# A change to a kernel

A Trainium2 kernel in Tile. Each change is traced through the code before it is run; then its result is given, and at the end why.

## The reference

~~~python
import numpy as np
import jax
import jax.numpy as jnp
def _softmax(x, axis=-1):
    return jax.nn.softmax(x, axis=axis)
def _gelu(x):
    return jax.nn.gelu(x, approximate=True)
def _silu(x):
    return jax.nn.silu(x)
def _sigmoid(x):
    return jax.nn.sigmoid(x)
def _layernorm(x, axis=-1, eps=1e-05):
    m = jnp.mean(x, axis=axis, keepdims=True)
    v = jnp.var(x, axis=axis, keepdims=True)
    return (x - m) / jnp.sqrt(v + eps)
def _scatter_add(tgt, idx, src, axis=0):
    return tgt.at[idx].add(src)
def _segment_sum(src, seg, n):
    return jax.ops.segment_sum(src, seg, n)
kernel_name = 'mk_sandwich_d1_jaxref_r8_c21502'
def setup_inputs(seed: int=0):
    np.random.seed(seed)
    _w = jnp.asarray
    def _L0_attn_setup():
        import jax, jax.numpy as jnp
        import numpy as np
        Q_DIM = 512
        N_HEADS = 32
        HEAD_DIM = 128
        INNER = N_HEADS * HEAD_DIM
        EPS = 1e-06
        def rms_norm(x, w):
            xf = x.astype(jnp.float32)
            var = jnp.mean(xf * xf, axis=-1, keepdims=True)
            return (w.astype(jnp.float32) * xf * jax.lax.rsqrt(var + EPS)).astype(x.dtype)
        key = jax.random.key(seed)
        ks = jax.random.split(key, 12)
        s = 1.0 / np.sqrt(Q_DIM)
        return {'hidden_states': jax.random.normal(ks[0], (2, 256, Q_DIM), dtype=jnp.float32), 'Wq': jax.random.normal(ks[1], (Q_DIM, INNER), dtype=jnp.float32) * s, 'bq': jnp.zeros((INNER,), dtype=jnp.float32), 'Wk': jax.random.normal(ks[2], (Q_DIM, INNER), dtype=jnp.float32) * s, 'bk': jnp.zeros((INNER,), dtype=jnp.float32), 'Wv': jax.random.normal(ks[3], (Q_DIM, INNER), dtype=jnp.float32) * s, 'bv': jnp.zeros((INNER,), dtype=jnp.float32), 'Wo': jax.random.normal(ks[4], (INNER, Q_DIM), dtype=jnp.float32) * s, 'bo': jnp.zeros((Q_DIM,), dtype=jnp.float32), 'gq': jnp.ones((INNER,), dtype=jnp.float32), 'gk': jnp.ones((INNER,), dtype=jnp.float32)}
    _L0_attn_in = _L0_attn_setup()
    def _L0_ffn_setup():
        import jax, jax.numpy as jnp
        import numpy as np
        MAX_THRESHOLD = 1.0 / 8.0
        SCALING = 32.0 / 16.0
        key = jax.random.key(seed)
        ks = jax.random.split(key, 8)
        B_, S, D, O, E, R = (4, 256, 512, 512, 8, 16)
        sd = 1.0 / np.sqrt(D)
        return {'x': jax.random.normal(ks[0], (B_, S, D), jnp.float32), 'W_base': jax.random.normal(ks[1], (O, D), jnp.float32) * sd, 'b_base': jax.random.normal(ks[2], (O,), jnp.float32) * 0.01, 'W_gate': jax.random.normal(ks[3], (E, D), jnp.float32) * sd, 'W_thr': jax.random.normal(ks[4], (1, D), jnp.float32) * sd, 'b_thr': jax.random.normal(ks[5], (1,), jnp.float32) * 0.01, 'A': jax.random.normal(ks[6], (E, R, D), jnp.float32) * sd, 'B': jax.random.normal(ks[7], (O,), jnp.float32)[None, :, None] * jnp.zeros((E, O, R), jnp.float32) + jax.random.normal(jax.random.fold_in(key, 7), (E, O, R), jnp.float32) * (1.0 / np.sqrt(R))}
    _L0_ffn_in = _L0_ffn_setup()
    _d = {'L0_attn_hidden_states': _L0_attn_in['hidden_states'], 'L0_attn_Wq': _L0_attn_in['Wq'], 'L0_attn_bq': _L0_attn_in['bq'], 'L0_attn_Wk': _L0_attn_in['Wk'], 'L0_attn_bk': _L0_attn_in['bk'], 'L0_attn_Wv': _L0_attn_in['Wv'], 'L0_attn_bv': _L0_attn_in['bv'], 'L0_attn_Wo': _L0_attn_in['Wo'], 'L0_attn_bo': _L0_attn_in['bo'], 'L0_attn_gq': _L0_attn_in['gq'], 'L0_attn_gk': _L0_attn_in['gk'], 'L0_ffn_W_base': _L0_ffn_in['W_base'], 'L0_ffn_b_base': _L0_ffn_in['b_base'], 'L0_ffn_W_gate': _L0_ffn_in['W_gate'], 'L0_ffn_W_thr': _L0_ffn_in['W_thr'], 'L0_ffn_b_thr': _L0_ffn_in['b_thr'], 'L0_ffn_A': _L0_ffn_in['A'], 'L0_ffn_B': _L0_ffn_in['B']}
    _x0 = _d['L0_attn_hidden_states']
    _d['L0_attn_hidden_states'] = jax.random.normal(jax.random.fold_in(jax.random.key(seed), 1), (2, 512, 512), dtype=_x0.dtype)
    del _x0
    return _d
def reference(L0_attn_hidden_states, L0_attn_Wq, L0_attn_bq, L0_attn_Wk, L0_attn_bk, L0_attn_Wv, L0_attn_bv, L0_attn_Wo, L0_attn_bo, L0_attn_gq, L0_attn_gk, L0_ffn_W_base, L0_ffn_b_base, L0_ffn_W_gate, L0_ffn_W_thr, L0_ffn_b_thr, L0_ffn_A, L0_ffn_B):
    def _L0_attn_ref(hidden_states, Wq, bq, Wk, bk, Wv, bv, Wo, bo, gq, gk):
        import jax, jax.numpy as jnp
        import numpy as np
        Q_DIM = 512
        N_HEADS = 32
        HEAD_DIM = 128
        INNER = N_HEADS * HEAD_DIM
        EPS = 1e-06
        def rms_norm(x, w):
            xf = x.astype(jnp.float32)
            var = jnp.mean(xf * xf, axis=-1, keepdims=True)
            return (w.astype(jnp.float32) * xf * jax.lax.rsqrt(var + EPS)).astype(x.dtype)
        B, S, _ = hidden_states.shape
        q = hidden_states @ Wq + bq
        k = hidden_states @ Wk + bk
        v = hidden_states @ Wv + bv
        q = rms_norm(q, gq)
        k = rms_norm(k, gk)
        q = q.reshape(B, S, N_HEADS, HEAD_DIM).transpose(0, 2, 1, 3)
        k = k.reshape(B, S, N_HEADS, HEAD_DIM).transpose(0, 2, 1, 3)
        v = v.reshape(B, S, N_HEADS, HEAD_DIM).transpose(0, 2, 1, 3)
        scale = 1.0 / np.sqrt(HEAD_DIM)
        attn = jnp.einsum('bhqd,bhkd->bhqk', q.astype(jnp.float32), k.astype(jnp.float32)) * scale
        attn = jax.nn.softmax(attn, axis=-1)
        out = jnp.einsum('bhqk,bhkd->bhqd', attn, v.astype(jnp.float32))
        out = out.transpose(0, 2, 1, 3).reshape(B, S, INNER).astype(hidden_states.dtype)
        return out @ Wo + bo
    def _L0_ffn_ref(x, W_base, b_base, W_gate, W_thr, b_thr, A, B):
        import jax, jax.numpy as jnp
        import numpy as np
        MAX_THRESHOLD = 1.0 / 8.0
        SCALING = 32.0 / 16.0
        base = jnp.einsum('bsd,od->bso', x, W_base) + b_base
        D = x.shape[-1]
        xf = x.reshape(-1, D)
        gate_logits = jax.nn.softmax(xf @ W_gate.T, axis=-1)
        thresholds = jax.nn.sigmoid(xf @ W_thr.T + b_thr) * MAX_THRESHOLD
        adapted = gate_logits - thresholds
        selected = (adapted >= 0).astype(x.dtype)
        weights = adapted * selected
        wsum = jnp.sum(weights, axis=-1, keepdims=True)
        wsum = jnp.where(wsum == 0, jnp.ones_like(wsum), wsum)
        weights = weights / wsum
        h = jnp.einsum('nd,erd->ner', xf, A)
        moe = jnp.einsum('ner,ne,eor->no', h, weights, B) * SCALING
        out = base + moe.reshape(base.shape)
        return out
    x = L0_attn_hidden_states
    x = x + _layernorm(_L0_attn_ref(_layernorm(x, axis=-1), L0_attn_Wq, L0_attn_bq, L0_attn_Wk, L0_attn_bk, L0_attn_Wv, L0_attn_bv, L0_attn_Wo, L0_attn_bo, L0_attn_gq, L0_attn_gk), axis=-1)
    x = x + _layernorm(_L0_ffn_ref(_layernorm(x, axis=-1), L0_ffn_W_base, L0_ffn_b_base, L0_ffn_W_gate, L0_ffn_W_thr, L0_ffn_b_thr, L0_ffn_A, L0_ffn_B), axis=-1)
    return x
_drawn_inputs = setup_inputs
def setup_inputs(seed=0):
    import zlib
    import numpy as np
    out = dict(_drawn_inputs(seed))
    spreads = {'L0_attn_bq': (0.0, 0.1),
     'L0_attn_bk': (0.0, 0.8),
     'L0_attn_bv': (0.0, 0.1),
     'L0_attn_bo': (0.0, 0.1),
     'L0_attn_gq': (1.0, 0.2),
     'L0_attn_gk': (1.0, 0.2)}
    factors = {'L0_ffn_b_base': 8.0}
    for name, (base, spread) in spreads.items():
        noise = np.random.default_rng([zlib.crc32(name.encode()), seed]).standard_normal(out[name].shape)
        drawn = base * np.exp(spread * noise) if base else spread * noise
        out[name] = jnp.asarray(drawn.astype(out[name].dtype))
    for name, factor in factors.items():
        out[name] = (out[name] * factor).astype(out[name].dtype)
    return out
~~~

## The kernel

This version passes the check below. Parts that the changes do not touch are left out, as marked.

~~~python
from contextlib import ExitStack
import concourse.bass as bass
import concourse.tile as tile
from concourse import mybir
from concourse.bass import ts
from concourse.bass_isa import ReduceOp
from concourse.masks import make_identity
from concourse._compat import with_exitstack
F32 = mybir.dt.float32
AF = mybir.ActivationFunctionType
ALU = mybir.AluOpType
AX = mybir.AxisListType
P = 128
S = 512
D = 512
H = 32
INNER = H * P
NT = S // P
NK = D // P
GH = 4
E, R = 8, 16
ET = mybir.EngineType
IN_ORDER = {ET.PE, ET.DVE, ET.Activation, ET.Pool}
LN_EPS = 1e-5
RMS_EPS = 1e-6
@with_exitstack
def kernel_body(ctx: ExitStack, tc: tile.TileContext, x, wq, wk, wv, wo, vecs, rows, wbase, gates, bexp, out):
    nc = tc.nc
    B = x.shape[0]
    N = H * B
# ... lines 31 to 43 stand in the diff
    def tt(name):
        return tmp.tile([P, 512], F32, tag="tmp", name=name)
    def wide(name):
        return spool.tile([P, NT, 512], F32, tag="wide", name=name)
    turn_of = [0]
    def pt(name, tag=None):
        if tag is None:
            tag = ("ps", "aux")[turn_of[0] % 2]
            turn_of[0] += 1
        return psum.tile([P, 512], F32, tag=tag, name=name)
    def load_x(b, t, name):
        xt = xpool.tile([P, D], F32, tag="x", name=f"{name}{b}_{t}")
        nc.sync.dma_start(out=xt, in_=x[b, ts(t, P), :])
        return xt
    def load_w(src, name):
        w = wpool.tile([P, 4, 512], F32, tag="w", name=name)
        nc.sync.dma_start(out=w, in_=src.rearrange("(c p) f -> p c f", p=P))
        return w
    xs = [[load_x(b, t, "x") for t in range(NT)] for b in range(B)]
    wq0 = load_w(wq[:, ts(0, GH * P)], "w_q0")
    ident = const.tile([P, P], F32, tag="ident", name="ident")
    make_identity(nc, ident)
    ones = const.tile([P, P], F32, tag="ones", name="ones")
    nc.gpsimd.memset(ones, 1.0)
    epst = const.tile([P, 3], F32, tag="epst", name="epst")
    nc.gpsimd.memset(epst[:, 0:1], LN_EPS)
    nc.gpsimd.memset(epst[:, 1:2], RMS_EPS)
    nc.gpsimd.memset(epst[:, 2:3], P * RMS_EPS)
    vec = const.tile([P, 5, H], F32, tag="vec", name="vec")
    nc.sync.dma_start(out=vec, in_=vecs)
    bq, bk, bv = (vec[:, i, :] for i in range(3))
    row = const.tile([P, 2 * D + 1], F32, tag="row", name="row")
    nc.sync.dma_start(out=row, in_=rows.partition_broadcast(P))
    bo_b, bbase_b, bthr = row[:, 0:D], row[:, D : 2 * D], row[:, 2 * D : 2 * D + 1]
    nbthr = const.tile([P, 1], F32, tag="nbthr", name="nbthr")
    def norms(srcs, name):
        waiting = []
        def ready():
            i, mv, rs = waiting.pop(0)
            nc.vector.reciprocal(rs, rs)
            shift = small.tile([P, 1], F32, tag="shift", name=f"shift_{name}_{i}")
            nc.vector.scalar_tensor_tensor(shift, mv[:, 0:1], -1.0, rs, ALU.mult, ALU.mult)
            return i, rs, shift
        for i, src in enumerate(srcs):
            st = small.tile([P, 6], F32, tag="st", name=f"st_{name}_{i}")
            mv = small.tile([P, 2], F32, tag="mv", name=f"mv_{name}_{i}")
            nc.vector.bn_stats(st, src)
            nc.vector.bn_aggr(mv, st)
            rs = small.tile([P, 1], F32, tag="rs", name=f"rs_{name}_{i}")
            nc.scalar.activation(rs, mv[:, 1:2], AF.Sqrt, bias=epst[:, 0:1], scale=1.0)
            waiting.append((i, mv, rs))
            if i > 0:
                yield ready()
        yield ready()
    def norm_transposed(tiles, name, tag):
        n = wide(f"n_{name}")
        pss = [pt(f"nt_{name}_{c}", tag) for c in range(NK)]
        for i, rs, shift in norms(tiles, name):
            nc.scalar.activation(n[:, i, :], tiles[i], AF.Identity, bias=shift, scale=rs)
            for c in range(NK):
                nc.tensor.transpose(pss[c][:, ts(i, P)], n[:, i, ts(c, P)], ident)
        outs = []
        for c in range(NK):
            o = npool.tile([P, 512], F32, tag="nT", name=f"nT_{name}_{c}")
            if c % 2 == 0:
                nc.vector.tensor_copy(o, pss[c])
            else:
                nc.scalar.copy(o, pss[c])
            outs.append(o)
        return outs
    def token_sums(xTs):
        (b11, b21), (b12, b22) = ((xT[0:2], xT[2:4]) for xT in xTs)
        t1, t2, t3, t4 = (
            [xpool.tile([P, 512], F32, tag="x", name=f"t{i + 1}_{c}") for c in range(2)] for i in range(4)
        )
        for c in range(2):
            nc.vector.tensor_tensor(t1[c], b12[c], b11[c], ALU.subtract)
            nc.vector.tensor_tensor(t2[c], b22[c], t1[c], ALU.subtract)
            nc.vector.tensor_tensor(t3[c], b22[c], b12[c], ALU.subtract)
            nc.vector.tensor_tensor(t4[c], b21[c], t2[c], ALU.subtract)
        return [t1, t2, t3, t4]
    def weight_sums(w, name):
        a11, a12, a21, a22 = w[:, 0:2, 0:256], w[:, 2:4, 0:256], w[:, 0:2, 256:512], w[:, 2:4, 256:512]
        out = [vpool.tile([P, 2, 256], F32, tag="v", name=f"s{i + 1}_{name}") for i in range(4)]
        s1, s2, s3, s4 = out
        nc.gpsimd.tensor_tensor(s1, a21, a22, ALU.add)
        nc.gpsimd.tensor_tensor(s2, s1, a11, ALU.subtract)
# ... lines 131 to 137 stand in the diff
        for g in range(G):
            a11, a12, a22, s1, s2, s3, s4 = parts
            if g + 1 < G:
                w = load_w(w_src[:, ts(g + 1, GH * P)], f"w_{name}{g + 1}")
                parts = weight_sums(w, f"{name}{g + 1}")
            def product(i, a, x, j):
                ps = pt(f"p{i}_{name}{g}_{j}")
                for c in range(2):
                    nc.tensor.matmul(ps, a[:, c, ts(j, P)], x[c], start=(c == 0), stop=(c == 1))
                return ps
            def column(v, j):
                return v[:, g * GH + j : g * GH + j + 1]
            def tile_of(what, j):
                return opool.tile([P, 512], F32, tag="o", name=f"{what}_{name}{g}_{j}")
            def head(b, j):
                return pool.tile([P, 512], F32, tag=name, name=f"{name}{b}_{g * GH + j}")
            def keep_it(o, b, j):
                h = g * GH + j
                if b not in begun:
                    begun.add(b)
                    nc.scalar.activation(accs[b], o, AF.Square)
                else:
# ... lines 160 to 167 stand in the diff
            for j in two:
                ps = product(1, a11, xTs[0][0:2], j)
                nc.scalar.activation(u1[j], ps, AF.Identity, bias=column(bias, j), scale=1.0)
            for j in two:
                ps = product(2, a12, xTs[0][2:4], j)
                o = head(0, j)
                nc.vector.tensor_tensor(o, ps, u1[j], ALU.add)
                keep_it(o, 0, j)
            if len(xTs) < B:
# ... lines 177 to 201 stand in the diff
                nc.vector.tensor_tensor(o, ps, u2[j], ALU.add)
                keep_it(o, 1, j)
            yield g
    def attention():
        xTs = [norm_transposed(xs[0], "a0", "aux")]
        nc.vector.tensor_scalar(nbthr, bthr, -1.0, None, ALU.mult)
        gqk = const.tile([P, H], F32, tag="gqk", name="gqk")
        nc.vector.tensor_tensor(gqk, vec[:, 3, :], vec[:, 4, :], ALU.mult)
        same = const.tile([P, 4, 32], F32, tag="same", name="same")
        for i in range(4):
# ... lines 212 to 238 stand in the diff
                nc.tensor.matmul(ssk[:, t : t + 1], acck[b][:, ts(t, P)], ones[:, 0:1], start=True, stop=True)
            nc.scalar.activation(rks[b], ssk[:, 0:NT], AF.Sqrt, bias=epst[:, 2:3], scale=float(P) / INNER)
            nc.vector.reciprocal(rks[b], rks[b])
        vs, wos = {}, {}
# ... lines 243 to 310 stand in the diff
                nc.sync.dma_start(out=v, in_=keptv[b, g, t])
                vs[b, g, t] = v
        qs, kk = {}, {}
        def fetch(i):
            h, b = divmod(i, B)
# ... lines 316 to 326 stand in the diff
            s = wide(f"s{b}_{h}")
            for k in range(NT):
# ... lines 329 to 347 stand in the diff
            nc.vector.transpose(dT, d)
            part = small.tile([P, 16], F32, tag="part", name=f"part{i}")
            nc.vector.tensor_reduce(part, dT.rearrange("p (j r) -> p j r", r=32), AX.X, ALU.add)
            return part
        def reciprocals(i, part):
            psd = pt(f"psd{i}", "ps")
            nc.tensor.matmul(psd[:, 0:16], same.rearrange("p i c -> p (i c)"), part, start=True, stop=True)
            inv = small.tile([P, 16], F32, tag="inv", name=f"inv{i}")
            nc.vector.reciprocal(inv, psd[:, 0:16])
            r = tt(f"r{i}")
            nc.vector.transpose(
                r.rearrange("p (j c) -> p j c", c=32), inv.unsqueeze(2).to_broadcast([P, 16, 32])
            )
            return r
        def below_top(i):
            s, top = ss[i], ms[i]
            nc.vector.tensor_tensor(s, s, top.unsqueeze(1).to_broadcast([P, NT, 512]), ALU.subtract)
        def exponentials(i):
            nc.scalar.activation(ss[i], ss[i], AF.Exp)
        os = {}
        def weighted(i):
            h, b = divmod(i, B)
            g, j = divmod(h, GH)
            po = pt(f"o{b}_{h}", "aux")
            for k in range(NT):
                nc.tensor.matmul(po, vs[b, g, k][:, ts(j, P)], ss[i][:, k, :], start=(k == 0), stop=(k == NT - 1))
            return po
        def divided(i, po, r):
            h, b = divmod(i, B)
            o = opool.tile([P, 512], F32, tag="o", name=f"oh{b}_{h}")
# ... lines 378 to 384 stand in the diff
            for j in range(GH):
# ... lines 386 to 409 stand in the diff
                fetch(i + 3)
            if n == 2:
# ... lines 412 to 441 stand in the diff
        for add in adds:
            add()
        adds = [outward(NG - 1, NT + n, "aux") for n in range(NT)]
        for b in range(B):
            x2 = ys[b * NT : (b + 1) * NT]
            for _ in residual(again[b], x2, f"r{b}"):
                pass
            if b == 0:
                first = ffn(0, x2, wb, gate_sb, bexp_sb)
                next(first)
                for add in adds:
                    add()
                next(first)
            else:
                second = ffn(1, x2, wb, gate_sb, bexp_sb)
                for part in (second, first, first, second, second):
                    next(part)
                for _ in first:
                    pass
                for _ in second:
                    pass
    def residual(xts, ys, name):
        waiting = []
        def add():
            i, rs = waiting.pop(0)
            nc.vector.scalar_tensor_tensor(ys[i], ys[i], rs, xts[i], ALU.mult, ALU.add)
            return i
        for i, rs, shift in norms(ys, name):
            nc.scalar.activation(xts[i], xts[i], AF.Identity, bias=shift, scale=1.0)
            if waiting:
                yield add()
            waiting.append((i, rs))
        yield add()
    def ffn(b, xs, w, gate_sb, bexp_sb):
        xT = norm_transposed(xs, f"f{b}", "ps" if b == 0 else "aux")
        yield
        hs = wide(f"hs{b}")[:, :, 0 : E * R + E + 1]
        for t in range(NT):
            ps = pt(f"hg{b}_{t}", "aux")
            for c in range(NK):
                nc.tensor.matmul(
                    ps[:, 0 : E * R + E + 1], xT[c][:, ts(t, P)], gate_sb[:, c, :], start=(c == 0), stop=(c == NK - 1)
                )
            nc.scalar.copy(hs[:, t, :], ps[:, 0 : E * R + E + 1])
        pss = []
        for t in range(NT):
            ps = pt(f"f{b}_{t}", "ps")
            for c in range(NK):
                nc.tensor.matmul(ps, xT[c][:, ts(t, P)], w[:, c, :], start=(c == 0), stop=False)
            pss.append(ps)
        yield
        def sm(name, n=NT):
            return small.tile([P, n], F32, tag=name, name=f"{name}{b}", bufs=1)
        def per_token(v):
            return v.unsqueeze(2).to_broadcast([P, NT, E])
        gl = hs[:, :, E * R : E * R + E]
        mx = sm("gmx")
        nc.vector.tensor_reduce(mx, gl, AX.X, ALU.max)
        ew = small.tile([P, NT, E], F32, tag="ew", name=f"ew{b}", bufs=1)
        nc.vector.tensor_tensor(ew, gl, per_token(mx), ALU.subtract)
        nc.scalar.activation(ew, ew, AF.Exp)
        thr = sm("thr")
        nc.scalar.activation(thr, hs[:, :, E * R + E], AF.Exp, bias=nbthr, scale=-1.0)
        nc.vector.tensor_scalar(thr, thr, 8.0, 8.0, ALU.mult, ALU.add)
        nc.vector.reciprocal(thr, thr)
        se = sm("gse")
        nc.vector.tensor_reduce(se, ew, AX.X, ALU.add)
        nc.vector.reciprocal(se, se)
        nc.vector.tensor_tensor(ew, ew, per_token(se), ALU.mult)
        nc.vector.tensor_tensor(ew, ew, per_token(thr), ALU.subtract)
        nc.vector.tensor_scalar(ew, ew, 0.0, None, ALU.max)
        ws = sm("gws")
        nc.vector.tensor_reduce(ws, ew, AX.X, ALU.add)
        iz = sm("giz")
        nc.vector.tensor_scalar(iz, ws, 0.0, None, ALU.is_equal)
        nc.vector.tensor_tensor(ws, ws, iz, ALU.add)
        nc.vector.reciprocal(ws, ws)
        nc.vector.tensor_scalar(ws, ws, 2.0, None, ALU.mult)
        nc.vector.tensor_tensor(ew, ew, per_token(ws), ALU.mult)
        pst = pt(f"hT{b}", "aux")
        for t in range(NT):
            hw = tt(f"hw{b}_{t}")
            nc.vector.tensor_tensor(
                hw[:, 0 : E * R].rearrange("p (e r) -> p e r", r=R),
                hs[:, t, 0 : E * R].rearrange("p (e r) -> p e r", r=R),
                ew[:, t, :].unsqueeze(2).to_broadcast([P, E, R]),
                ALU.mult,
            )
            nc.tensor.transpose(pst[:, ts(t, P)], hw[:, 0:P], ident)
        yield
        hT = tt(f"hwT{b}")
        nc.scalar.copy(hT, pst)
        zs = []
        for t in range(NT):
            nc.tensor.matmul(pss[t], hT[:, ts(t, P)], bexp_sb, start=False, stop=True)
            z = vpool.tile([P, 512], F32, tag="v", name=f"z{b}_{t}")
            nc.vector.tensor_tensor(z, pss[t], bbase_b, ALU.add)
            zs.append(z)
        yield
        for t in residual(xs, zs, f"z{b}"):
            nc.sync.dma_start(out=out[b, ts(t, P), :], in_=zs[t])
# ... lines 543 to 548 left out
):
# ... lines 550 to 553 left out
    arrays = {
        "x": L0_attn_hidden_states,
        "wq": L0_attn_Wq,
        "wk": L0_attn_Wk,
        "wv": L0_attn_Wv,
        "wo": L0_attn_Wo,
        "vecs": np.stack([np.asarray(v).reshape(H, P).T for v in head_vectors], axis=1),
        "rows": np.concatenate([np.asarray(v).reshape(-1) for v in (L0_attn_bo, L0_ffn_b_base, L0_ffn_b_thr)]),
        "wbase": np.asarray(L0_ffn_W_base).T,
        "gates": np.concatenate(
            [np.asarray(L0_ffn_A).reshape(E * R, D), np.asarray(L0_ffn_W_gate), np.asarray(L0_ffn_W_thr)], axis=0
        ).T,
        "bexp": np.asarray(L0_ffn_B).transpose(0, 2, 1).reshape(E * R, D),
# ... lines 567 to 570 left out
    args = [nc.dram_tensor(k, v.shape, mybir.dt.from_np(v.dtype), kind="ExternalInput").ap() for k, v in arrays.items()]
    args.append(nc.dram_tensor("out", shape, F32, kind="ExternalOutput").ap())
# ... lines 573 to 576 left out
~~~

## The check

Each version is built for the chip and then run in the instruction-level simulator with its race detector on. The run must end, and the outputs must be finite and agree with the reference within bounds. A version can fail by a data race, a semaphore race, a deadlock, NaN or inf, wrong values, a read of memory that it has not written, or a refusal by the build. The simulator fills memory that was never written with NaN and refuses most reads of bytes that still belong to an earlier tile. Tile gives a tile its slot at its first write; tiles of one tag take their slots in the order in which the code first writes them, while other ready work may be reordered; a deadlock over slots is found when the kernel is built.

## Change 1, to the kernel above

~~~diff
--- before.py
+++ after.py
@@ -31,13 +31,16 @@
     const = ctx.enter_context(tc.tile_pool(name="const", bufs=1))
     xpool = ctx.enter_context(tc.tile_pool(name="xpool", bufs=B * NT))
     npool = ctx.enter_context(tc.tile_pool(name="npool", bufs=B * NK))
-    vpool = ctx.enter_context(tc.tile_pool(name="vpool", bufs=2 * B * NT))
+    ypool = ctx.enter_context(tc.tile_pool(name="ypool", bufs=B * NT))
+    upool = ctx.enter_context(tc.tile_pool(name="upool", bufs=7))
+    vpool = ctx.enter_context(tc.tile_pool(name="vpool", bufs=3 * NT))
     qpool = ctx.enter_context(tc.tile_pool(name="qpool", bufs=5))
     kpool = ctx.enter_context(tc.tile_pool(name="kpool", bufs=5))
-    opool = ctx.enter_context(tc.tile_pool(name="opool", bufs=GH * B + 8))
+    opool = ctx.enter_context(tc.tile_pool(name="opool", bufs=GH * B + 5))
     spool = ctx.enter_context(tc.tile_pool(name="spool", bufs=3))
     tmp = ctx.enter_context(tc.tile_pool(name="tmp", bufs=6))
-    wpool = ctx.enter_context(tc.tile_pool(name="wpool", bufs=4))
+    wpool = ctx.enter_context(tc.tile_pool(name="wpool", bufs=2))
+    hpool = ctx.enter_context(tc.tile_pool(name="hpool", bufs=3))
     small = ctx.enter_context(tc.tile_pool(name="small", bufs=4))
     psum = ctx.enter_context(tc.tile_pool(name="psum", bufs=4, space=bass.MemoryType.PSUM))
     dram = ctx.enter_context(tc.tile_pool(name="dram", bufs=1, space=bass.MemoryType.DRAM))
@@ -131,7 +134,7 @@
         nc.gpsimd.tensor_tensor(s3, a11, a21, ALU.subtract)
         nc.gpsimd.tensor_tensor(s4, a12, s2, ALU.subtract)
         return [a11, a12, a22] + out
-    def project(xTs, sums, w_src, bias, step, name, pool, keep, accs, w, gain=None):
+    def project(xTs, sums, w_src, bias, step, name, pool, keep, accs, w, between=lambda: None):
         G = H // GH
         begun = set()
         parts = weight_sums(w, f"{name}0")
@@ -160,8 +163,6 @@
                     sq = tt(f"sq_{name}{b}_{h}")
                     nc.scalar.activation(sq, o, AF.Square)
                     nc.gpsimd.tensor_tensor(accs[b], accs[b], sq, ALU.add)
-                if gain is not None:
-                    nc.scalar.activation(o, o, AF.Copy, scale=gain[:, h : h + 1])
                 nc.sync.dma_start(out=keep[b, h], in_=o)
             two = range(2)
             u1 = [tile_of("u1", j) for j in two]
@@ -177,25 +178,30 @@
                 xTs.append(norm_transposed(xs[1], "a1", "aux"))
                 sums.extend(token_sums(xTs))
             t1, t2, t3, t4 = sums
+            between()
             u2 = [tile_of("u2", j) for j in two]
             for j in two:
                 ps = product(6, s2, t2, j)
                 nc.vector.tensor_tensor(u2[j], ps, u1[j], ALU.add)
+            between()
             u3 = [tile_of("u3", j) for j in two]
             for j in two:
                 ps = product(7, s3, t3, j)
                 nc.vector.scalar_tensor_tensor(u3[j], ps, column(step, j), u2[j], ALU.add, ALU.add)
+            between()
             for j in two:
                 ps = product(4, a22, t4, j)
                 o = head(0, j + 2)
                 nc.vector.tensor_tensor(o, ps, u3[j], ALU.add)
                 keep_it(o, 0, j + 2)
+            between()
             for j in two:
                 ps = product(5, s1, t1, j)
                 o = head(1, j + 2)
                 nc.vector.tensor_tensor(o, ps, u3[j], ALU.add)
                 nc.vector.tensor_tensor(u2[j], ps, u2[j], ALU.add)
                 keep_it(o, 1, j + 2)
+            between()
             for j in two:
                 ps = product(3, s4, xTs[1][2:4], j)
                 o = head(1, j)
@@ -212,27 +218,56 @@
             rows32 = slice(32 * i, 32 * i + 32)
             for j in range(4):
                 nc.vector.tensor_copy(same[rows32, j, :], ident[rows32, rows32])
-        rqs = [const.tile([P, 512], F32, tag=f"rq{b}", name=f"rq{b}") for b in range(B)]
+        rqs = [ypool.tile([P, 512], F32, tag="y", name=f"rq{b}") for b in range(B)]
         rks = [const.tile([P, NT], F32, tag=f"rk{b}", name=f"rk{b}") for b in range(B)]
         keptq = dram.tile([B, H, P, 512], F32, tag="q", name="keptq")
         keptk = dram.tile([B, H, P, 512], F32, tag="k", name="keptk")
-        accq = [const.tile([P, 512], F32, tag=f"accq{b}", name=f"accq{b}") for b in range(B)]
-        acck = [const.tile([P, 512], F32, tag=f"acck{b}", name=f"acck{b}") for b in range(B)]
+        G = GH * B
+        NG = H // GH
+        accq = [ypool.tile([P, 512], F32, tag="y", name=f"accq{b}") for b in range(B)]
+        acck = [ypool.tile([P, 512], F32, tag="y", name=f"acck{b}") for b in range(B)]
         steps = const.tile([P, 2, H], F32, tag="steps", name="steps")
         for i in range(2):
             of, to = (v.rearrange("p (g j) -> p g j", j=GH) for v in (vec[:, i, :], steps[:, i, :]))
             nc.vector.tensor_tensor(to[:, :, 0:2], of[:, :, 2:4], of[:, :, 0:2], ALU.subtract)
+        keptw = dram.tile([NG // 2, 4, 2, P, 512], F32, tag="w", name="keptw")
+        wvq = wv.rearrange("(k c p) (q f) -> k c p q f", p=P, c=2, f=512)
+        def value_sums(p, c):
+            a11, a12, a21, a22 = ws = [kpool.tile([P, 512], F32, tag="k", name=f"a{i}_v{p}_{c}") for i in range(4)]
+            for w, (q, k) in zip(ws, ((0, 0), (0, 1), (1, 0), (1, 1))):
+                nc.sync.dma_start(out=w, in_=wvq[k, c, :, 2 * p + q, :])
+            s1, s3, s4 = a22, a21, a12
+            s2 = kpool.tile([P, 512], F32, tag="k", name=f"s2_v{p}_{c}")
+            nc.gpsimd.tensor_tensor(s1, a21, a22, ALU.add)
+            nc.gpsimd.tensor_tensor(s2, s1, a11, ALU.subtract)
+            nc.gpsimd.tensor_tensor(s3, a11, a21, ALU.subtract)
+            nc.gpsimd.tensor_tensor(s4, a12, s2, ALU.subtract)
+            for i, w in enumerate((s1, s2, s3, s4)):
+                nc.sync.dma_start(out=keptw[p, i, c], in_=w)
+        keptqs = dram.tile([B, H, P, 512], F32, tag="qs", name="keptqs")
+        def scaled(i):
+            h, b = divmod(i, B)
+            q = qpool.tile([P, 512], F32, tag="q", name=f"qr{b}_{h}")
+            nc.sync.dma_start(out=q, in_=keptq[b, h])
+            nc.vector.scalar_tensor_tensor(q, q, gqk[:, h : h + 1], rqs[b], ALU.mult, ALU.mult)
+            nc.sync.dma_start(out=keptqs[b, h], in_=q)
+        pending = []
+        def scale_some():
+            for _ in range(2):
+                if pending:
+                    scaled(pending.pop(0))
         sums4 = []
-        for _ in project(xTs, sums4, wq, bq, steps[:, 0, :], "q", qpool, keptq, accq, wq0, gqk):
-            pass
+        for g in project(xTs, sums4, wq, bq, steps[:, 0, :], "q", qpool, keptq, accq, wq0):
+            value_sums(g // 2, g % 2)
         wk0 = load_w(wk[:, ts(0, GH * P)], "w_k0")
-        for g in project(xTs, sums4, wk, bk, steps[:, 1, :], "k", kpool, keptk, acck, wk0):
+        for g in project(xTs, sums4, wk, bk, steps[:, 1, :], "k", kpool, keptk, acck, wk0, between=scale_some):
             if g == 0:
                 for b in range(B):
                     ssq = pt(f"ssq{b}")
                     nc.tensor.matmul(ssq, ones, accq[b], start=True, stop=True)
                     nc.scalar.activation(rqs[b], ssq, AF.Sqrt, bias=epst[:, 1:2], scale=1.0 / INNER)
                     nc.vector.reciprocal(rqs[b], rqs[b])
+                pending.extend(range(N))
         def key_scales(b):
             ssk = pt(f"ssk{b}")
             for t in range(NT):
@@ -243,68 +278,55 @@
         def load_wo(g):
             wos[g] = load_w(wo[ts(g, GH * P), :], f"wo{g}")
         keptv = dram.tile([B, H // GH, NT, P, 512], F32, tag="v", name="keptv")
-        def value_weights(p):
-            wa, wb = (load_w(wv[:, ts(2 * p + i, GH * P)], f"wv{2 * p + i}") for i in range(2))
-            a11, a12, a21, a22 = ([w[:, i + c, :] for c in range(2)] for w in (wa, wb) for i in (0, 2))
-            s1, s2, s3, s4 = (
-                [vpool.tile([P, 512], F32, tag="v", name=f"s{i + 1}_v{p}_{c}") for c in range(2)] for i in range(4)
-            )
-            for c in range(2):
-                nc.gpsimd.tensor_tensor(s1[c], a21[c], a22[c], ALU.add)
-                nc.gpsimd.tensor_tensor(s2[c], s1[c], a11[c], ALU.subtract)
-                nc.gpsimd.tensor_tensor(s3[c], a11[c], a21[c], ALU.subtract)
-                nc.gpsimd.tensor_tensor(s4[c], a12[c], s2[c], ALU.subtract)
-            return a11, a12, a22, s1, s2, s3, s4
         def values():
             t1, t2, t3, t4 = sums4
             (b11, b21), (_, b22) = ((xT[0:2], xT[2:4]) for xT in xTs)
-            parts = value_weights(0)
-            for p in range(H // GH // 2):
-                a11, a12, a22, s1, s2, s3, s4 = parts
-                for tiles in ((0, 1), (2, 3)):
-                    def product(i, a, x, t):
-                        ps = pt(f"v{i}_{p}_{t}")
-                        for c in range(2):
-                            nc.tensor.matmul(ps, x[c][:, ts(t, P)], a[c], start=(c == 0), stop=(c == 1))
-                        return ps
-                    def tile_of(what, t):
-                        return opool.tile([P, 512], F32, tag="o", name=f"{what}_v{p}_{t}")
-                    def keep(b, half, t, ps, u):
-                        o = tile_of(f"o{b}{half}", t)
-                        nc.vector.tensor_tensor(o, ps, u, ALU.add)
-                        nc.sync.dma_start(out=keptv[b, 2 * p + half, t], in_=o)
-                    u1, u2, u3 = {}, {}, {}
-                    for t in tiles:
-                        ps = product(1, a11, b11, t)
-                        u1[t] = tile_of("u1", t)
-                        nc.scalar.copy(u1[t], ps)
-                    yield
-                    for t in tiles:
-                        keep(0, 0, t, product(2, a12, b21, t), u1[t])
-                    yield
-                    for t in tiles:
-                        ps = product(6, s2, t2, t)
-                        u2[t] = tile_of("u2", t)
-                        nc.vector.tensor_tensor(u2[t], ps, u1[t], ALU.add)
-                    yield
-                    for t in tiles:
-                        ps = product(7, s3, t3, t)
-                        u3[t] = tile_of("u3", t)
-                        nc.vector.tensor_tensor(u3[t], ps, u2[t], ALU.add)
-                    yield
-                    for t in tiles:
-                        keep(0, 1, t, product(4, a22, t4, t), u3[t])
-                    yield
-                    for t in tiles:
-                        ps = product(5, s1, t1, t)
-                        keep(1, 1, t, ps, u3[t])
-                        nc.vector.tensor_tensor(u2[t], ps, u2[t], ALU.add)
-                    if tiles[0] > 0 and p + 1 < H // GH // 2:
-                        parts = value_weights(p + 1)
-                    yield
-                    for t in tiles:
-                        keep(1, 0, t, product(3, s4, b22, t), u2[t])
-                    yield
+            def weights(p, i):
+                w = hpool.tile([P, 2, 512], F32, tag="h", name=f"w{i}_v{p}")
+                if i in (1, 2, 4):
+                    q, k = ((0, 0), (0, 1), None, (1, 1))[i - 1]
+                    nc.sync.dma_start(out=w, in_=wvq[k, :, :, 2 * p + q, :].rearrange("c p f -> p c f"))
+                else:
+                    nc.sync.dma_start(out=w, in_=keptw[p, {5: 0, 6: 1, 7: 2, 3: 3}[i]].rearrange("c p f -> p c f"))
+                return w
+            order = ((1, b11), (2, b21), (6, t2), (7, t3), (4, t4), (5, t1), (3, b22))
+            todo = [(p, tiles, i, x) for p in range(NG // 2) for tiles in ((0, 1), (2, 3)) for i, x in order]
+            ws = [weights(p, i) for p, _, i, _ in todo[0:2]]
+            u1, u2, u3 = {}, {}, {}
+            for n, (p, tiles, i, x) in enumerate(todo):
+                w = ws.pop(0)
+                if n + 2 < len(todo):
+                    ws.append(weights(todo[n + 2][0], todo[n + 2][2]))
+                for t in tiles:
+                    ps = pt(f"v{i}_{p}_{t}", "aux")
+                    for c in range(2):
+                        nc.tensor.matmul(ps, x[c][:, ts(t, P)], w[:, c, :], start=(c == 0), stop=(c == 1))
+                    def tile_of(what):
+                        return upool.tile([P, 512], F32, tag="u", name=f"{what}_v{p}_{t}")
+                    def exits(i=i, p=p, t=t, ps=ps, tile_of=tile_of):
+                        def keep(b, half, u):
+                            o = tile_of(f"o{b}{half}")
+                            nc.vector.tensor_tensor(o, ps, u, ALU.add)
+                            nc.sync.dma_start(out=keptv[b, 2 * p + half, t], in_=o)
+                        if i == 1:
+                            u1[t] = tile_of("u1")
+                            nc.scalar.copy(u1[t], ps)
+                        elif i == 2:
+                            keep(0, 0, u1[t])
+                        elif i == 6:
+                            u2[t] = u1[t]
+                            nc.vector.tensor_tensor(u2[t], ps, u1[t], ALU.add)
+                        elif i == 7:
+                            u3[t] = tile_of("u3")
+                            nc.vector.tensor_tensor(u3[t], ps, u2[t], ALU.add)
+                        elif i == 4:
+                            keep(0, 1, u3[t])
+                        elif i == 5:
+                            keep(1, 1, u3[t])
+                            nc.vector.tensor_tensor(u2[t], ps, u2[t], ALU.add)
+                        else:
+                            keep(1, 0, u2[t])
+                    yield exits
         def fetch_v(b, g):
             for t in range(NT):
                 v = vpool.tile([P, 512], F32, tag="v", name=f"v{b}_{g}_{t}")
@@ -316,11 +338,8 @@
             k = kpool.tile([P, 512], F32, tag="k", name=f"kh{b}_{h}")
             nc.sync.dma_start(out=k, in_=keptk[b, h])
             q = qpool.tile([P, 512], F32, tag="q", name=f"qh{b}_{h}")
-            nc.sync.dma_start(out=q, in_=keptq[b, h])
+            nc.sync.dma_start(out=q, in_=keptqs[b, h])
             qs[i], kk[i] = q, k
-        def scaled(i):
-            h, b = divmod(i, B)
-            nc.gpsimd.tensor_tensor(qs[i], qs[i], rqs[b], ALU.mult)
         ss, ms = {}, {}
         def scores(i):
             h, b = divmod(i, B)
@@ -329,19 +348,23 @@
                 ps = pt(f"pss{b}_{h}_{k}", "ps")
                 nc.tensor.matmul(ps, kk[i][:, ts(k, P)], qs[i], start=True, stop=True)
                 nc.scalar.activation(s[:, k, :], ps, AF.Copy, scale=rks[b][:, k : k + 1])
-            m = tt(f"m{b}_{h}")
+            ss[i] = s
+        def top_of(i):
+            if i == N:
+                return
+            s = ss[i]
+            m = tt(f"m{i}")
             nc.vector.tensor_tensor(m, s[:, 0, :], s[:, 1, :], ALU.max)
             nc.vector.tensor_tensor(m, m, s[:, 2, :], ALU.max)
             nc.vector.tensor_tensor(m, m, s[:, 3, :], ALU.max)
-            top = tt(f"top{b}_{h}")
-            nc.gpsimd.partition_all_reduce(top, m, P, ReduceOp.max)
-            ss[i], ms[i] = s, top
+            ms[i] = tt(f"top{i}")
+            nc.gpsimd.partition_all_reduce(ms[i], m, P, ReduceOp.max)
         def sums(i):
             s = ss[i]
             d = tt(f"d{i}")
-            nc.gpsimd.tensor_tensor(d, s[:, 0, :], s[:, 1, :], ALU.add)
-            nc.gpsimd.tensor_tensor(d, d, s[:, 2, :], ALU.add)
-            nc.gpsimd.tensor_tensor(d, d, s[:, 3, :], ALU.add)
+            nc.vector.tensor_tensor(d, s[:, 0, :], s[:, 1, :], ALU.add)
+            nc.vector.tensor_tensor(d, d, s[:, 2, :], ALU.add)
+            nc.vector.tensor_tensor(d, d, s[:, 3, :], ALU.add)
             return d
         def turned(i, d):
             dT = tt(f"dT{i}")
@@ -378,7 +401,7 @@
             nc.vector.tensor_tensor(o, po, r, ALU.mult)
             nc.scalar.activation(o, o, AF.Identity, bias=bv[:, h : h + 1], scale=1.0)
             os[b, h] = o
-        ys = [xpool.tile([P, 512], F32, tag="x", name=f"y{n}") for n in range(B * NT)]
+        ys = [ypool.tile([P, 512], F32, tag="y", name=f"y{n}") for n in range(B * NT)]
         def outward(g, n, tag=None):
             b, t = divmod(n, NT)
             ps = pt(f"psy{b}_{g}_{t}", tag or "aux")
@@ -386,24 +409,21 @@
                 o = os[b, g * GH + j]
                 nc.tensor.matmul(ps, o[:, ts(t, P)], wos[g][:, j, :], start=(j == 0), stop=(j == GH - 1))
             return lambda: nc.vector.tensor_tensor(ys[n], ps, bo_b if g == 0 else ys[n], ALU.add)
-        G = GH * B
-        NG = H // GH
         v_steps = values()
-        steps_of_v, kept_back = 7 * 2 * NG // 2, 14
-        for n in range(steps_of_v - kept_back):
-            next(v_steps)
-            if n in (1, 2):
-                key_scales(n - 1)
-            if n == steps_of_v - kept_back - 6:
+        for n in range(28):
+            next(v_steps)()
+            if n in (2, 4):
+                key_scales(n // 2 - 1)
+            if n == 12:
                 for i in range(3):
                     fetch(i)
-                for i in range(2):
-                    scaled(i)
-            if n == steps_of_v - kept_back - 4:
+            if n == 18:
                 scores(0)
+                top_of(0)
         for b in range(B):
             fetch_v(b, 0)
-        po = d = None
+        left = 28 * (NG // 2 - 1)
+        po = None
         for i in range(N):
             g, n = divmod(i, G)
             if i + 3 < N:
@@ -412,30 +432,33 @@
                 load_wo(g)
             if n >= G - 2 and g + 1 < NG:
                 fetch_v(n - G + 2, g + 1)
-            if i + 2 < N:
-                scaled(i + 2)
+            part = turned(i - 1, sums(i - 1)) if i > 0 else None
             below_top(i)
             if i + 1 < N:
                 scores(i + 1)
             exponentials(i)
-            for _ in range(14 * (i + 1) // G - 14 * i // G if i < G else 0):
-                next(v_steps)
+            if i > 0:
+                divided(i - 1, po, reciprocals(i - 1, part))
+            exits = []
+            want = 28 * (i + 1) // G if i < G else 28 + 56 * (i + 1 - G) // (5 * G - 4)
+            while left and 84 - left < want:
+                exits.append(next(v_steps))
+                left -= 1
             adds = [outward(g - 1, n)] if g > 0 else []
-            part = turned(i - 1, d) if i > 0 else None
-            for add in adds:
-                add()
-            last, po = po, weighted(i)
-            if i > 0:
-                divided(i - 1, last, reciprocals(i - 1, part))
-            d = sums(i)
-        divided(N - 1, po, reciprocals(N - 1, turned(N - 1, d)))
+            top_of(i + 1)
+            for work in exits + adds:
+                work()
+            po = weighted(i)
+        divided(N - 1, po, reciprocals(N - 1, turned(N - 1, sums(N - 1))))
         again = [[kpool.tile([P, 512], F32, tag="k", name=f"xr{b}_{t}") for t in range(NT)] for b in range(B)]
         for b in range(B):
             for t in range(NT):
                 nc.sync.dma_start(out=again[b][t], in_=x[b, ts(t, P), :])
         wb = load_w(wbase, "wb")
-        we = wpool.tile([P, 4 * 512], F32, tag="w", name="we")
-        bexp_sb, gate_sb = we[:, 0:D], we[:, D : D + NK * (E * R + E + 1)].rearrange("p (c f) -> p c f", c=NK)
+        bexp_sb = hpool.tile([P, 2, 512], F32, tag="h", name="bexp_sb")[:, 0, :]
+        gate_sb = hpool.tile([P, 1024], F32, tag="h", name="gate_sb")[:, 0 : NK * (E * R + E + 1)].rearrange(
+            "p (c f) -> p c f", c=NK
+        )
         nc.sync.dma_start(out=gate_sb, in_=gates.rearrange("(c p) f -> p c f", p=P))
         nc.sync.dma_start(out=bexp_sb, in_=bexp)
         adds = [outward(NG - 1, n, "ps") for n in range(NT)]
~~~

### Trace

1. Hunks in order.
- Pools: new `ypool` (8), `upool` (7), `hpool` (3 of [P,2,512]); `vpool` 16→12, `opool` 16→13, `wpool` 4→2.
- `project`: `gain` removed, `between()` called at five places per group.
- `rqs`, `accq`, `acck` move to tag "y"; new `value_sums` (tag "k", DRAM `keptw`); new `scaled` (tag "q", DRAM `keptqs`); `pending` and `scale_some`.
- `values` rewritten: weights through tag "h", results through tag "u", PSUM tag "aux", one `yield exits` per tile.
- `fetch` reads `keptqs`; the old `scaled` is gone.
- `top_of` split from `scores`; `sums` moves to VectorE.
- `ys` moves to tag "y"; prologue and main loop reordered.
- `bexp_sb` and `gate_sb` move to tag "h".

2. SBUF space, KiB per partition, against the about 208 usable given by the Trainium skill's page "SBUF — State Buffer". Pools: x 16, n 16, y 16, u 14, v 24, q 10, k 10, o 26, s 24, tmp 12, w 16, h 12, total 196 KiB = 200,704 B. `const`: ident 512, ones 512, vec 640, row 4,100, same 512, steps 256, gqk 128, epst, nbthr and rks under 128 each, about 7.2 KB. `small` adds about 1.3 KB. Total about 209,000 B against about 212,800 B. The old version: 16+16+32+10+10+32+24+12+32 = 184 KiB, plus 12 KiB of `rq`/`accq`/`acck` in `const`, also 196 KiB. The new footprint equals the old one and fits.

3. Are all scaled queries written? `pending.extend(range(N))` runs after k group 0, with N = 64. `between()` fires 5 times per group and pops 2 each time. Groups 1 to 7 give 7×10 = 70 ≥ 64, so every `keptqs[b, h]` is written before `fetch`. Previously the gain came after the Square and `rqs` came later. Now `(q * gqk[:, h]) * rqs[b]` yields the same product, and `rqs` is written before `pending` fills. `project` allocates heads with `tag=name`, so tag "q" is free during the k pass.

4. `value_sums` slots and aliasing. Five "k" tiles in five slots, during the q pass, when `kpool` is otherwise idle. `s1=a21+a22` goes into a22, `s2=s1-a11` into a fresh tile, `s3=a11-a21` into a21 after s1 read it, and `s4=a12-s2` into a12. Each GpSimd operation stays on its own partitions. g = 0..7 gives p 0..3 and c 0..1, which fills `keptw`. The index `wvq[k, c, :, 2p+q]` is row (2k+c)·128+p and column block 2p+q; (q,k) = (0,1) is old `wa[:, 2+c]` = a12, and (1,0) is `wb[:, c]` = a21. In `weights`, i=1,2,4 map to a11, a12, a22, and 5,6,7,3 map to s1, s2, s3, s4, which matches the old products.

5. `wpool` with 2 slots: `load_w` for g+1 needs the slot of g−1, whose readers sit in the earlier group. `wo{g}` loads at n == 2 of group g, while `wo{g-2}` had its last reader in group g−1. `wb` takes the slot of `wo6`, last read in group 7. No cycle arises.

6. Count of value steps: 4×2×7×2 = 112 yields; 28 in the prologue, `left` = 84. For i<8, `want` = 3,7,10,14,17,21,24,28. For i≥8, `want` = 28+56(i−7)//36, which reaches 84 at i=43.
- p=0 finishes in the prologue, before `fetch_v(b, 0)` and `fetch_v(0,1)` at i=6.
- p=1 (groups 2,3) finishes at i=7, first fetched at i=14.
- p=2 needs 56: i=25 gives 28+56·18//36 = 56; group 4 is fetched at i=30,31.
- p=3 finishes at i=43; group 6 is fetched at i=46.
Every `keptv` read follows its write in program order.

7. Deferred `exits` and "aux" slots (4). Trip i=1 has 4 value products; each is written by TensorE before any exit is traced. Before them, `po` of i−1 is released by `divided(i-1)`, traced earlier in the trip. So 4 live tiles fit, and `weighted(i)` waits only for the first exit, traced before it. For g>0 there are at most 2 exits plus `psy`, 3 live tiles. `divided` needs `psd` from "ps"; the four score tiles are released by ScalarE copies that depend on nothing later. The default arguments `i=i, p=p, t=t, ps=ps` bind the per-tile values. `tile_of` closes over `p` and `t` late, but only for names. A trip's exits can repeat a name, such as `o00_v1_1`; whether the builder refuses that is not shown in the printed lines.

8. Tag "u" (7). Long-lived tiles per pair: u1[t0], u1[t1] (aliased as u2) and u3[t0], u3[t1], 4 in all; the `o` tiles are freed by their DMA. With `u2[t] = u1[t]`, the in-place add at i=6 follows `keep(0,0,u1[t])` on VectorE, and u1 is not needed afterwards. Tag "h" (3): w_n, w_{n+1}, w_{n+2}; the new load takes the slot of w_{n−1}, whose matmuls precede it.

9. Tag "y" (8): rq 2, accq 2, acck 2. The `ys` are first written at i=8, after the `ssq` matmuls, `scaled` and `key_scales` have done the last reads of those six. All 8 `ys` get slots. `xpool` now holds the 8 `sums4` tiles until i=42 with no later competitor, and `npool` keeps `xTs` until i=43, long before `ffn`.

10. Tag "v" (12): at i = 8g+6, groups (0,g) and (1,g) hold 8 tiles and `fetch_v(0,g+1)` adds 4, making 12. At i = 8g+7, `fetch_v(1,g+1)` needs (0,g), last read by `weighted(8g+6)` in the previous trip, so those slots come free. In `project`, two sets of sums take 8 slots.

11. Tag "o" (13): the 8 heads of group g−1 are read by `outward(g-1, n)`; b=0 heads until n=3, b=1 heads until n=7. `divided(i-1)` writes head 8g−1 at n=0 (8 live), then n=1..3 give 11. At n=4 the four b=0 heads are free, so 7+1 = 8; n=7 gives 11; the next n=0 frees four more. The peak is 11, or 12 with lag, below 13. In `project`, u1, u2 and u3 take 6.

12. Tag "wide" (3): in trip i, s(i−1) was last read by `weighted(i-1)` and `sums(i-1)`, both traced before `scores(i+1)`; live tiles are i−1, i, i+1. Tag "tmp" (6): d, dT, top(i), r, m, top(i+1). `sums(i-1)` reads s after `exponentials(i-1)` of the previous trip. `ms[i]` exists from `top_of(i)` in the trip before, `top_of(0)` covers i=0, and `i == N` returns early. `part` and `po` both refer to i−1 when `divided` runs. Tags "q" and "k" hold i+1..i+3 plus one. `again` (8 tiles in 5 "k" slots) is an unchanged line; b=1 tiles 1..3 wait on `residual` of b=0, and Tile may reorder the later loads around them.

13. Tail: `gate_sb` spans 4×137 = 548 ≤ 1024 columns; both "h" tiles are 4 KiB and the value weights are long released. `bo_b` still seeds `ys` at g == 0. VectorE takes at most one PSUM input in each new add.

14. Weighing: no unwritten read, wrong index or slot cycle was found. The riskiest new access is four deferred value products filling all "aux" slots in trips 1, 3, 5 and 7, closed by `divided(i - 1, po, ...)` standing before the `while` loop and `work()` before `po = weighted(i)`. Residual risks are the tight space and repeated tile names. The forecast is a pass.

Verdict before the run: it passes the check (chance of passing: 77 in 100).

### Result

The version passed the check.

## Why change 1 passed

A near version produced NaN or inf:

~~~text
NonfiniteError: keptv_2541 has 65536 nan elements, 100%
~~~

From that version to this one:

~~~diff
--- before.py
+++ after.py
@@ -441,5 +441,5 @@
                 divided(i - 1, po, reciprocals(i - 1, part))
             exits = []
-            want = 28 * (i + 1) // G if i < G else 28 + 56 * (i + 1 - G) // (5 * G)
+            want = 28 * (i + 1) // G if i < G else 28 + 56 * (i + 1 - G) // (5 * G - 4)
             while left and 84 - left < want:
                 exits.append(next(v_steps))
~~~

The most fragile place is the pacing of the deferred value steps against `fetch_v`, which reads `keptv`. The rule comes from the code and the check: a load of `keptv[b, g, t]` traced before its store has no earlier writer to wait on, and unwritten memory holds NaN in the simulator.

The last pair, p=3, writes groups 6 and 7. `fetch_v(0, 6)` is traced at the top of trip i=46, ahead of that trip's `while` loop. With `// (5 * G - 4)` the divisor is 36, so `want` reaches 28+56·36//36 = 84 at i=43 and all steps are traced. For p=2, `want` reaches 56 at i=25, ahead of `fetch_v(0, 4)` at i=30.

With `// (5 * G)` the divisor is 40: trip 45 gives 28+56·38//40 = 81, trip 46 gives 82, and 84 comes only at i=47. The last two steps are product 3 for tiles 2 and 3, whose `keep(1, 0, u2[t])` writes `keptv[1, 6, 2]` and `keptv[1, 6, 3]`. `fetch_v(1, 6)` at the top of trip 47 reads them first. The message's 65536 elements are one 128×512 tile, wholly NaN, likely the first of these two. On a chip the load would likely bring stale bytes (not run).

The trace in hindsight. Step 6 decided it: its counts (112 yields, 56 at i=25, 84 at i=43) recount correctly. Step 14 ranked the "aux" slots as riskiest instead; that closure holds.

Step 7 is right that a trip's exits can repeat a name, but its example `o00_v1_1` is false: `tile_of` takes `t` from the trip's last step, which is 0 in trips 0 and 1, so both of those tiles are named `o00_v1_0`, one in each trip. Within one trip, trip 0 names `u1_v1_0` twice and trip 2 names `o01_v1_1` twice.

The result settles that the space fits and repeated names are accepted. Step 2's `small` figure and step 12's `again` closure rested on estimates about the builder.

To carry over. When producer steps are deferred into a loop by a pacing formula, compute the trip at which each DRAM tile's store is traced and compare it with the trip and position of its load, for every batch index and the last group in particular.
